# A change to a kernel

A Trainium2 kernel in raw Bass. Each change is traced through the code before it is run; then its result is given, and at the end why.

## The inputs

From the reference program:

~~~python
kernel_name = 'mk_rec_standalone_d1_rec_r8_5ce131'
_drawn_inputs = setup_inputs
def setup_inputs(seed: int=0):
    np.random.seed(seed)
    _w = jnp.asarray
    def _rec_inputs():
        import jax
        import jax.numpy as jnp
        _rk = jax.random.key(seed)
        r_inputs = -0.00171016 + 1.00035 * jax.random.normal(jax.random.fold_in(_rk, 1), (512, 40, 32), jnp.float32)
        return r_inputs
    r_inputs = _rec_inputs()
    def _L0_rec_setup():
        import jax, jax.numpy as jnp
        import numpy as np
        B, F0, K = (256, 40, 32)
        CIN_SIZE = [200, 200]
        def _cin(inputs, params):
            Bb, F0_, Kk = inputs.shape
            res = inputs
            outs = []
            for wq, wk, wv, cw in params:
                x0_wk = inputs * wk
                x0_wv = inputs * wv
                xi_wq = res * wq
                phi = jnp.einsum('bfk,bgk->bkfg', x0_wk, xi_wq)
                alpha = jax.nn.softmax(phi, axis=2)
                x = alpha * jnp.transpose(x0_wv, (0, 2, 1))[:, :, :, None]
                x = x.reshape(Bb, Kk, -1)
                out = jnp.einsum('bkc,cj->bjk', x, cw[0])
                outs.append(out)
                res = out
            cat = jnp.concatenate(outs, axis=1)
            return cat.sum(axis=-1)
        key = jax.random.key(seed)
        ks = jax.random.split(key, 1 + 4 * len(CIN_SIZE))
        field_num = [F0] + CIN_SIZE
        d = {'inputs': jax.random.normal(ks[0], (B, F0, K), dtype=jnp.float32)}
        for i in range(len(CIN_SIZE)):
            d[f'wq{i}'] = jax.random.normal(ks[1 + 4 * i], (1, field_num[i], K), dtype=jnp.float32) * 0.05
            d[f'wk{i}'] = jax.random.normal(ks[2 + 4 * i], (1, F0, K), dtype=jnp.float32) * 0.05
            d[f'wv{i}'] = jax.random.normal(ks[3 + 4 * i], (1, F0, K), dtype=jnp.float32) * 0.05
            lim = (6.0 / (F0 * field_num[i] + field_num[i + 1])) ** 0.5
            d[f'cw{i}'] = jax.random.uniform(ks[4 + 4 * i], (1, F0 * field_num[i], field_num[i + 1]), minval=-lim, maxval=lim, dtype=jnp.float32)
        return d
    _L0_rec_all = _L0_rec_setup()
    _L0_rec_in = {k: v for k, v in _L0_rec_all.items() if k in ('wq0', 'wk0', 'wv0', 'cw0', 'wq1', 'wk1', 'wv1', 'cw1')}
    del _L0_rec_all
    return {'r_inputs': r_inputs, 'L0_rec_wq0': _L0_rec_in['wq0'], 'L0_rec_wk0': _L0_rec_in['wk0'], 'L0_rec_wv0': _L0_rec_in['wv0'], 'L0_rec_cw0': _L0_rec_in['cw0'], 'L0_rec_wq1': _L0_rec_in['wq1'], 'L0_rec_wk1': _L0_rec_in['wk1'], 'L0_rec_wv1': _L0_rec_in['wv1'], 'L0_rec_cw1': _L0_rec_in['cw1']}
def setup_inputs(seed=0):
    import zlib
    import numpy as np
    out = dict(_drawn_inputs(seed))
    spreads = {}
    factors = {'L0_rec_wq0': 8.0, 'L0_rec_wk0': 8.0, 'L0_rec_wq1': 64.0, 'L0_rec_wk1': 64.0}
    for name, (base, spread) in spreads.items():
        noise = np.random.default_rng([zlib.crc32(name.encode()), seed]).standard_normal(out[name].shape)
        drawn = base * np.exp(spread * noise) if base else spread * noise
        out[name] = jnp.asarray(drawn.astype(out[name].dtype))
    for name, factor in factors.items():
        out[name] = (out[name] * factor).astype(out[name].dtype)
    return out
~~~

## The kernel

This version passes the check below.

~~~python
import concourse.bass as bass
from concourse import mybir
from contextlib import ExitStack
B, F, K, J = 512, 40, 32, 200
G = J
P = 128
TILES = B * K // P
BT = P // K
KH = 16
U = P // KH
FA, FB = 5, 8
GU = 4
NA = 6
C0 = F * F
CH0 = 124
NCH0 = -(-C0 // CH0)
C1, CH1 = F * G, 125
NCH1 = C1 // CH1
CHUNKS = FA * 2
ARG_BANK = [0, 1, 2, 0, 1, 2, 0, 1, 2, 1]
ARG_BACK = [4, 2, 4, 3, 3, 3, 3, 3, 3, 2]
A_LEAD, EW_LEAD, SB_LEAD = 4, 3, 2
EW_STEPS = 7
Q_STEPS, Q_CASTS = 5, 6
def cin_kernel(nc, x_rows, x_units, w_rows, wv_units, cw0, cw1, ident_d, diag_a, sum_f, bcast_k, sum_k, fb_mask, out):
    f32, bf16 = mybir.dt.float32, mybir.dt.bfloat16
    ALU, ACT, AX = mybir.AluOpType, mybir.ActivationFunctionType, mybir.AxisListType
    with ExitStack() as ctx:
        def sb(name, shape, dt=f32):
            return ctx.enter_context(nc.sbuf_tensor(name, shape, dt))
        def pb(name, shape):
            return ctx.enter_context(nc.psum_tensor(name, shape, f32))
        def sem(name):
            return ctx.enter_context(nc.semaphore(name))
        a_parts = nc.dram_tensor("a_parts", (3, P, TILES * F), bf16, kind="Internal").ap()
        q_parts = nc.dram_tensor("q_parts", (2, 5, P, G), bf16, kind="Internal").ap()
        z_dram = nc.dram_tensor("z_dram", (B, F, G), f32, kind="Internal").ap()
        xt0 = sb("xt0", [P, F])
        xu = sb("xu", [P, 2, U * FA])
        w_sb = sb("w_sb", [P, 5, G])
        wvu = sb("wvu", [P, 2, FA])
        wv_mask = sb("wv_mask", [P, 2, FA, FB])
        fbm = sb("fbm", [P, FB])
        cw0_sb = sb("cw0_sb", [P, NCH0, J])
        big = sb("big", [P, NCH1, J])
        ident = sb("ident", [P, P])
        dga = sb("dga", [P, KH], bf16)
        ones_f = sb("ones_f", [P, 32])
        bck = sb("bck", [P, GU, P])
        ones_k = sb("ones_k", [P, 32])
        amx = sb("amx", [P, TILES])
        amn = sb("amn", [P, TILES])
        E = sb("E", [P, 4, FA, GU * G])
        a_rep = sb("a_rep", [NA * KH, 2, U * FA, FB], bf16)
        a_diag = sb("a_diag", [P, 2, U * FA, KH, FB], bf16)
        q_st = sb("q_st", [P, 2, U, G], bf16)
        q_out = sb("q_out", [P, 2, 5, G], bf16)
        v_st = sb("v_st", [P, 2, U, FA, 32])
        rS = sb("rS", [P, G])
        zS = sb("zS", [P, 2, 2 * G])
        ks = sb("ks", [BT, J])
        s0 = sb("s0", [P, 2, 6, F])
        s0m = sb("s0m", [P, 2])
        arg0 = sb("arg0", [P, 2, C0])
        w0 = sb("w0", [P, C0])
        y0T = sb("y0T", [P, NCH0, P])
        o0 = sb("o0", [P, J])
        qf = sb("qf", [P, 3, G])
        bigf = big[:].rearrange("p c j -> p (c j)")
        NX = TILES * F
        a1 = bigf[:, 0:NX]
        xr = E[:].rearrange("p s a g -> p (s a g)")[:, 0:NX]
        a_hi = bigf[:, NX:NX + NX // 2].bitcast(bf16)
        a_md = bigf[:, NX + NX // 2:2 * NX].bitcast(bf16)
        a_lo = bigf[:, 2 * NX:2 * NX + NX // 2].bitcast(bf16)
        psA = pb("psA", [P, 3, 512])
        psS = pb("psS", [P, 512])
        psB = pb("psB", [P, 512])
        psZ = pb("psZ", [P, 512])
        psM = pb("psM", [P, 2, 512])
        loaded = sem("loaded")
        loaded_x = sem("loaded_x")
        loaded_x0 = sem("loaded_x0")
        loaded_w = sem("loaded_w")
        loaded_cw1 = sem("loaded_cw1")
        prep = sem("prep")
        a_split = sem("a_split")
        a_stored = sem("a_stored")
        mask_ready = sem("mask_ready")
        diag_zeroed = sem("diag_zeroed")
        a_loaded = sem("a_loaded")
        a_built = sem("a_built")
        v_built = sem("v_built")
        q_stored = sem("q_stored")
        q_loaded = sem("q_loaded")
        arg_done = sem("arg_done")
        exp_done = sem("exp_done")
        sum_done = sem("sum_done")
        recip_done = sem("recip_done")
        spread_done = sem("spread_done")
        norm_done = sem("norm_done")
        z_done = sem("z_done")
        z_copied = sem("z_copied")
        z_stored = [sem(f"z_stored{h}") for h in range(2)]
        ew_step = sem("ew_step")
        prod0 = sem("prod0")
        sum0_done = sem("sum0_done")
        arg0_done = sem("arg0_done")
        exp0_done = sem("exp0_done")
        recip0_done = sem("recip0_done")
        w0_done = sem("w0_done")
        y0_done = sem("y0_done")
        misc_done = sem("misc_done")
        misc_used = sem("misc_used")
        q_steps = sem("q_steps")
        q_casts = sem("q_casts")
        ks_stored = sem("ks_stored")
        z_loaded = [sem(f"z_loaded{n}") for n in range(2)]
        f_tr = sem("f_tr")
        f_cp = sem("f_cp")
        f_mm = sem("f_mm")
        f_out = sem("f_out")
        out_stored = sem("out_stored")
        block = ctx.enter_context(nc.Block())
        NLOOP = (TILES - 6) // 2
        def tiles_of(engine, body):
            for t in range(2):
                body(t, t, True, True, True, True, True)
            with engine.Fori(1, NLOOP) as pair:
                for s in range(2):
                    body(pair * 2 + s, s, True, True, True, True, True)
            for t in range(2 * NLOOP, TILES):
                body(t, t % 2, t + A_LEAD < TILES, t + EW_LEAD < TILES, t + SB_LEAD < TILES, t + 2 < TILES, t + 1 < TILES)
        N_CONST = 9
        @block.sync
        def _(sp):
            sp.dma_start(xt0[:], x_rows[:, 0:F]).then_inc(loaded_x0, 16)
            sp.dma_start(w_sb[:], w_rows).then_inc(loaded_w, 16)
            sp.dma_start(xr, x_rows).then_inc(loaded_x, 16)
            for dst, src in ((ident[:], ident_d), (dga[:], diag_a), (ones_f[:], sum_f), (bck[:], bcast_k), (ones_k[:], sum_k),
                             (fbm[:], fb_mask), (wvu[:], wv_units)):
                sp.dma_start(dst, src).then_inc(loaded, 16)
            sp.dma_start(cw0_sb[0:CH0, 0:NCH0 - 1, :], cw0[0:CH0 * (NCH0 - 1)].rearrange("(c p) j -> p c j", p=CH0)).then_inc(loaded, 16)
            sp.dma_start(cw0_sb[0:C0 - CH0 * (NCH0 - 1), NCH0 - 1, :], cw0[CH0 * (NCH0 - 1):C0]).then_inc(loaded, 16)
            sp.wait_ge(ew_step, 3)
            sp.dma_start(xt0[:], x_rows[:, F:2 * F]).then_inc(loaded_x0, 16)
            sp.wait_ge(a_split, 3)
            for n, part in enumerate((a_hi, a_md, a_lo)):
                sp.dma_start(a_parts[n], part).then_inc(a_stored, 16)
            sp.wait_ge(a_stored, 48)
            sp.dma_start(big[0:CH1], cw1.rearrange("(c p) j -> p c j", p=CH1)).then_inc(loaded_cw1, 16)
            def load_a(t, s, t_now=None):
                sp.dma_start(xu[:, s], x_units[:, bass.ds(t * U * FA, U * FA)]).then_inc(a_loaded, 16)
                for n, part in enumerate((0, 1, 2, 0, 1, 0)):
                    if n == 3 and t_now is not None:
                        sp.wait_ge(ks_stored, 16 * (t_now + 1))
                    src = a_parts[part, :, bass.ds(t * F, F)].rearrange("(u k) f -> k u f", k=KH)
                    sp.dma_start(a_rep[n * KH:(n + 1) * KH, s].rearrange("p (u a) b -> p u (a b)", u=U), src).then_inc(a_loaded, 16)
            def move_q(t, s):
                sp.wait_ge(q_casts, Q_CASTS * (t + 1))
                sp.dma_start(q_parts[s].rearrange("n p g -> p n g"), q_out[:, s]).then_inc(q_stored, 16)
                sp.wait_ge(q_stored, (t + 1) * 16)
                for n, part in enumerate((0, 0, 0, 1, 1, 2, 3, 4)):
                    src = q_parts[s, part].rearrange("(u k) g -> k u g", k=KH)
                    sp.dma_start(q_st[n * KH:(n + 1) * KH, s], src).then_inc(q_loaded, 16)
            def load_x0(T):
                sp.dma_start(xt0[:], x_rows[:, bass.ds(T * F, F)]).then_inc(loaded_x0, 16)
            load_a(0, 0)
            for T in range(2, A_LEAD + 1):
                if T == A_LEAD:
                    for n in range(SB_LEAD):
                        sp.wait_ge(misc_used, 6 * (n + 1))
                        sp.dma_start(out[n * BT:(n + 1) * BT, 0:J], ks[:]).then_inc(ks_stored, 16)
                        if n == 0:
                            move_q(0, 0)
                            sp.wait_ge(ks_stored, 16)
                sp.wait_ge(ew_step, EW_STEPS * (T - 1) + 3)
                load_x0(T)
            sp.wait_ge(a_built, 1)
            load_a(1, 1)
            def body(t, s, eA, eB, sbk, nx2, nxt):
                if nxt:
                    move_q(t + 1, 1 - s)
                if not (isinstance(t, int) and t == 0):
                    store_z(2 * t - 1, 0)
                if eA and not (isinstance(t, int) and t + A_LEAD + 1 >= TILES):
                    sp.wait_ge(ew_step, EW_STEPS * (t + A_LEAD) + 3)
                    load_x0(t + A_LEAD + 1)
                if nx2:
                    sp.wait_ge(a_built, t + 2)
                    load_a(t + 2, s, t)
                store_z(2 * t, 1)
                if sbk:
                    if not nx2:
                        sp.wait_ge(ks_stored, 16 * (t + 1))
                    sp.wait_ge(misc_used, 6 * (t + SB_LEAD + 1))
                    sp.dma_start(out[bass.ds((t + SB_LEAD) * BT, BT), 0:J], ks[:]).then_inc(ks_stored, 16)
            def store_z(i, h):
                sp.wait_ge(z_copied, i + 1)
                zd = z_dram[bass.ds(2 * i, 2)]
                for fa in range(FA):
                    row = 32 * fa if fa < 4 else 96 + FB
                    sp.dma_start(zd[:, fa * FB:(fa + 1) * FB, :].rearrange("b f g -> f b g"),
                                 zS[row:row + FB, h].rearrange("f (b g) -> f b g", b=2)).then_inc(z_stored[h], 16)
            tiles_of(sp, body)
            store_z(2 * TILES - 1, 0)
            sp.wait_ge(ks_stored, 16 * TILES)
            for h in range(2):
                sp.wait_ge(z_stored[h], 16 * FA * TILES)
            zb = E[:].rearrange("p (n s) a g -> p n (s a g)", n=2)
            for n in range(B // P):
                if n > 1:
                    sp.wait_ge(f_tr, (n - 1) * NCH1 // 4)
                sp.dma_start(zb[:, n % 2], z_dram[n * P:(n + 1) * P].rearrange("b f g -> b (f g)")).then_inc(z_loaded[n % 2], 16)
            for n in range(B // P):
                sp.wait_ge(f_out, n + 1)
                sp.dma_start(out[n * P:(n + 1) * P, J:2 * J], w0[:, n * J:(n + 1) * J]).then_inc(out_stored, 16)
            sp.wait_ge(out_stored, 16 * (B // P))
        @block.tensor
        def _(pe):
            def arg_chunk(n, c, hs, s):
                fa, p = divmod(c, 2)
                bank = ARG_BANK[c]
                if not (isinstance(n, int) and n == 0 and c < 3):
                    pe.wait_ge(exp_done, n * CHUNKS + c - ARG_BACK[c] + 1)
                for j in range(2):
                    u = GU * hs + 2 * p + j
                    mm = nc.tensor.matmul(psA[:, bank, j * G:(j + 1) * G], a_diag[:, s, u * FA + fa].rearrange("p k b -> p (k b)"),
                                          q_st[:, s, u, :], start=True, stop=True)
                mm.then_inc(arg_done, 1)
            def group_ready(n, t, hs):
                if hs == 0:
                    pe.wait_ge(q_loaded, 16 * 8 * (t + 1))
                    pe.wait_ge(a_built, t + 1)
            def sums(i, e):
                pe.wait_ge(exp_done, (i + 1) * CHUNKS)
                pe.wait_ge(recip_done, i)
                for fa in range(FA):
                    for u in range(GU):
                        mm = nc.tensor.matmul(psS[32 * u:32 * u + 32, 0:G], ones_f[:], E[:, e, fa, u * G:(u + 1) * G],
                                              start=fa == 0, stop=fa == FA - 1)
                mm.then_inc(sum_done, 1)
            def spread(i, p):
                pe.wait_ge(recip_done, i + 1)
                pe.wait_ge(norm_done, 2 * i + p)
                for j in range(2):
                    mm = nc.tensor.matmul(psB[:, j * G:(j + 1) * G], bck[:, 2 * p + j, :], rS[:], start=True, stop=True)
                mm.then_inc(spread_done, 1)
            def ksum(i, b, h, s, e):
                pe.wait_ge(norm_done, 2 * i + b + 1)
                if b == 0:
                    pe.wait_ge(z_copied, i)
                for kh in range(2):
                    u = 2 * b + kh
                    for fa in range(FA):
                        q = min(fa, 3)
                        mm = nc.tensor.matmul(psZ[32 * q:32 * q + 32, b * G:(b + 1) * G], v_st[:, s, GU * h + u, fa, :],
                                              E[:, e, fa, u * G:(u + 1) * G],
                                              start=kh == 0 and fa < 4, stop=kh == 1 and fa != 3)
                if b == 1:
                    mm.then_inc(z_done, 1)
            def misc_free(T, j):
                if not (isinstance(T, int) and 6 * T + j < 2):
                    pe.wait_ge(misc_used, 6 * T + j - 1)
            def l0_transpose(T, j):
                if j == 0:
                    pe.wait_ge(y0_done, T + 1)
                misc_free(T, j)
                for c in range(4 * j, min(4 * j + 4, NCH0)):
                    n = min(CH0, C0 - c * CH0)
                    mm = nc.tensor.transpose(psM[0:n, j % 2, (c % 4) * P:(c % 4 + 1) * P], w0[:, c * CH0:c * CH0 + n], ident[:])
                mm.then_inc(misc_done, 1)
            def l0_product(T, c0, c1):
                if c0 == 0:
                    misc_free(T, 4)
                pe.wait_ge(misc_used, 6 * T + min((c1 - 1) // 4, 3) + 1)
                for c in range(c0, c1):
                    n = min(CH0, C0 - c * CH0)
                    mm = nc.tensor.matmul(psM[:, 0, 0:J], y0T[0:n, c, :], cw0_sb[0:n, c, :], start=c == 0, stop=c == NCH0 - 1)
                if c1 == NCH0:
                    mm.then_inc(misc_done, 1)
            def l0_ksum(T):
                misc_free(T, 5)
                pe.wait_ge(misc_used, 6 * T + 5)
                nc.tensor.matmul(psM[0:32, 1, 0:J], ones_k[:], o0[:], start=True, stop=True).then_inc(misc_done, 1)
            def body(t, s, eA, eB, sbk, nx2, nxt):
                T = t + SB_LEAD
                for h in range(2):
                    i = 2 * t + h
                    prev = not (isinstance(i, int) and i == 0)
                    before = (1, 1 - s, 2 * (1 - s) + 1) if h == 0 else (0, s, 2 * s)
                    args = nxt or h == 0
                    nh, ns = 1 - h, s if h == 0 else 1 - s
                    def chunks(*cs):
                        if args:
                            for c in cs:
                                arg_chunk(i + 1, c, nh, ns)
                    if prev:
                        spread(i - 1, 0)
                    if h == 0:
                        chunks(0, 1)
                    sums(i, 2 * s + h)
                    if sbk and h == 1:
                        l0_product(T, 8, 11)
                    if h == 1:
                        if args:
                            group_ready(i + 1, t + 1, nh)
                        chunks(0, 1)
                    chunks(2, 3)
                    if sbk and h == 0:
                        l0_transpose(T, 0)
                        l0_transpose(T, 1)
                    if prev:
                        spread(i - 1, 1)
                    if sbk and h == 1:
                        l0_product(T, 11, NCH0)
                    chunks(4, 5)
                    if sbk and h == 0:
                        l0_transpose(T, 2)
                        l0_transpose(T, 3)
                    if prev:
                        ksum(i - 1, 0, *before)
                    chunks(6, 7)
                    if sbk and h == 0:
                        l0_product(T, 0, 4)
                    if sbk and h == 1:
                        l0_ksum(T)
                    if prev:
                        ksum(i - 1, 1, *before)
                    chunks(8, 9)
                    if sbk and h == 0:
                        l0_product(T, 4, 8)
            pe.wait_ge(loaded, 16 * N_CONST)
            for T in range(SB_LEAD):
                for j in range(4):
                    l0_transpose(T, j)
                l0_product(T, 0, NCH0)
                l0_ksum(T)
            group_ready(0, 0, 0)
            pe.wait_ge(diag_zeroed, 1)
            pe.wait_ge(v_built, 1)
            for c in range(CHUNKS):
                arg_chunk(0, c, 0, 0)
            def body_v(t, s, eA, eB, sbk, nx2, nxt):
                if nxt:
                    pe.wait_ge(v_built, t + 1)
                else:
                    pe.wait_ge(v_built, TILES)
                body(t, s, eA, eB, sbk, nx2, nxt)
            tiles_of(pe, body_v)
            last = 2 * TILES - 1
            spread(last, 0)
            spread(last, 1)
            ksum(last, 0, 1, (TILES - 1) % 2, last % 4)
            ksum(last, 1, 1, (TILES - 1) % 2, last % 4)
            zb = E[:].rearrange("p (n s) a g -> p n (s a g)", n=2)
            pe.wait_ge(loaded_cw1, 16)
            for n in range(B // P):
                pe.wait_ge(z_loaded[n % 2], 16 * (n // 2 + 1))
                def product(r):
                    pe.wait_ge(f_cp, n * NCH1 // 4 + r + 1)
                    for c in range(4 * r, 4 * r + 4):
                        mm = nc.tensor.matmul(psZ[:, 0:J], y0T[0:CH1, (c % 8), :], big[0:CH1, c, :], start=c == 0, stop=c == NCH1 - 1)
                    mm.then_inc(f_mm, 1)
                for r in range(NCH1 // 4):
                    m = n * NCH1 // 4 + r
                    if m >= 2:
                        pe.wait_ge(f_cp, m - 1)
                    for c in range(4 * r, 4 * r + 4):
                        mm = nc.tensor.transpose(psM[0:CH1, r % 2, (c % 4) * P:(c % 4 + 1) * P], zb[:, n % 2, c * CH1:(c + 1) * CH1], ident[:])
                    mm.then_inc(f_tr, 1)
                    if r == 0 and n:
                        pe.wait_ge(f_out, n)
                    if r:
                        product(r - 1)
                product(NCH1 // 4 - 1)
        @block.scalar
        def _(act):
            def exps(n, e, cs):
                for c in cs:
                    act.wait_ge(arg_done, n * CHUNKS + c + 1)
                    if c == 0 and not (isinstance(n, int) and n < 4):
                        act.wait_ge(z_done, n - 3)
                    nc.scalar.activation(E[:, e, c // 2, (c % 2) * 2 * G:(c % 2 + 1) * 2 * G], psA[:, ARG_BANK[c], 0:2 * G],
                                         ACT.Exp).then_inc(exp_done, 1)
            def exp0(T, s):
                act.wait_ge(arg0_done, T + 1)
                nc.scalar.activation(arg0[:, s], arg0[:, s], ACT.Exp).then_inc(exp0_done, 1)
            def chunk_copy(T, j):
                act.wait_ge(misc_done, 6 * T + j + 1)
                if j == 3:
                    nc.scalar.copy(y0T[0:C0 - CH0 * 12, 12, :], psM[0:C0 - CH0 * 12, 1, 0:P]).then_inc(misc_used, 1)
                else:
                    nc.scalar.copy(y0T[0:CH0, 4 * j:4 * j + 4, :].rearrange("p c n -> p (c n)"), psM[0:CH0, j % 2, :]).then_inc(misc_used, 1)
            def out_copy(T):
                act.wait_ge(misc_done, 6 * T + 5)
                if not (isinstance(T, int) and T == 0):
                    act.wait_ge(q_steps, Q_STEPS * (T - 1) + 1)
                nc.scalar.copy(o0[:], psM[:, 0, 0:J]).then_inc(misc_used, 1)
            def ks_copy(T, s):
                act.wait_ge(misc_done, 6 * T + 6)
                act.wait_ge(ks_stored, 16 * T)
                nc.scalar.copy(ks[:], psM[0:BT, 1, 0:J]).then_inc(misc_used, 1)
            def q_cast(T, s, step):
                q, m, r = (qf[:, n, :] for n in range(3))
                if step == 0:
                    act.wait_ge(q_steps, Q_STEPS * T + 1)
                    if not (isinstance(T, int) and T < 2):
                        act.wait_ge(q_stored, 16 * (T - 1))
                    nc.scalar.copy(q_out[:, s, 0, :], q).then_inc(q_casts, 1)
                    nc.scalar.activation(m, q, ACT.Copy, scale=amx[:, bass.ds(T, 1)]).then_inc(q_casts, 1)
                elif step == 1:
                    act.wait_ge(q_steps, Q_STEPS * T + 3)
                    nc.scalar.copy(q_out[:, s, 3, :], m).then_inc(q_casts, 1)
                    nc.scalar.copy(q_out[:, s, 1, :], r).then_inc(q_casts, 1)
                else:
                    act.wait_ge(q_steps, Q_STEPS * T + 5)
                    nc.scalar.copy(q_out[:, s, 4, :], m).then_inc(q_casts, 1)
                    nc.scalar.copy(q_out[:, s, 2, :], r).then_inc(q_casts, 1)
            def z_copy(i, h, n):
                act.wait_ge(z_done, i + 1)
                act.wait_ge(z_stored[h], 16 * FA * n)
                nc.scalar.copy(zS[:, h], psZ[:, 0:2 * G]).then_inc(z_copied, 1)
            def body(t, s, eA, eB, sbk, nx2, nxt):
                T = t + SB_LEAD
                for h in range(2):
                    i = 2 * t + h
                    args = nxt or h == 0
                    e = (2 * s + h + 1) % 4
                    def chunks(*cs):
                        if args:
                            exps(i + 1, e, cs)
                    chunks(0, 1, 2, 3)
                    if h == 0 and nxt:
                        q_cast(t + 1, 1 - s, 1)
                    if sbk and h == 0:
                        chunk_copy(T, 0)
                        chunk_copy(T, 1)
                    chunks(4, 5)
                    if sbk and h == 0:
                        chunk_copy(T, 2)
                        chunk_copy(T, 3)
                    if h == 0 and nxt:
                        q_cast(t + 1, 1 - s, 2)
                    if sbk and h == 1:
                        out_copy(T)
                    chunks(6, 7)
                    if eA and h == 1:
                        exp0(t + A_LEAD, s)
                    if sbk and h == 1:
                        ks_copy(T, s)
                    chunks(8, 9)
                    if sbk and h == 1:
                        q_cast(T, s, 0)
                    if not (isinstance(i, int) and i == 0):
                        z_copy(i - 1, h, t if h else t - 1)
            for T in range(A_LEAD):
                exp0(T, T % 2)
                if 1 <= T <= SB_LEAD:
                    for j in range(4):
                        chunk_copy(T - 1, j)
                    out_copy(T - 1)
                    ks_copy(T - 1, T - 1)
                    q_cast(T - 1, T - 1, 0)
                    if T == 1:
                        q_cast(0, 0, 1)
                        q_cast(0, 0, 2)
            exps(0, 0, range(CHUNKS))
            tiles_of(act, body)
            z_copy(2 * TILES - 1, 0, TILES - 1)
            for m in range(B // P * NCH1 // 4):
                act.wait_ge(f_tr, m + 1)
                if m >= 2:
                    act.wait_ge(f_mm, m - 1)
                nc.scalar.copy(y0T[0:CH1, 4 * (m % 2):4 * (m % 2) + 4, :].rearrange("p c n -> p (c n)"),
                               psM[0:CH1, m % 2, :]).then_inc(f_cp, 1)
        @block.gpsimd
        def _(pool):
            def build_a(t, s):
                pool.wait_ge(a_loaded, 16 * (NA + 1) * (t + 1))
                if not (isinstance(t, int) and t < 2):
                    pool.wait_ge(arg_done, 2 * CHUNKS * (t - 1))
                nc.gpsimd.tensor_tensor(a_diag[0:NA * KH, s],
                                        a_rep[:, s].unsqueeze(2).to_broadcast((NA * KH, U * FA, KH, FB)),
                                        dga[0:NA * KH].unsqueeze(1).unsqueeze(3).to_broadcast((NA * KH, U * FA, KH, FB)),
                                        ALU.mult).then_inc(a_built, 1)
            def build_v(t, s):
                pool.wait_ge(a_loaded, 16 * (NA + 1) * (t + 1))
                if not (isinstance(t, int) and t < 2):
                    pool.wait_ge(z_done, 2 * (t - 1))
                xt = xu[:, s].rearrange("p (b h a) -> p h b a", h=2, a=FA)
                vt = v_st[:, s].rearrange("p (b h) a c -> p h b a c", h=2)
                for kh in range(2):
                    for lo, hi, col in ((0, 4, 0), (4, 5, FB)):
                        last = nc.gpsimd.tensor_tensor(vt[:, kh, :, lo:hi, col:col + FB],
                                                       xt[:, kh, :, lo:hi].unsqueeze(3).to_broadcast((P, U // 2, hi - lo, FB)),
                                                       wv_mask[:, kh, lo:hi].unsqueeze(1).to_broadcast((P, U // 2, hi - lo, FB)), ALU.mult)
                last.then_inc(v_built, 1)
            def product0(T, s):
                pool.wait_ge(ew_step, EW_STEPS * T + 3)
                if not (isinstance(T, int) and T < 2):
                    pool.wait_ge(y0_done, T - 1)
                nc.gpsimd.tensor_tensor(arg0[:, s].rearrange("p (f g) -> p f g", f=F), s0[:, s, 0].unsqueeze(2).to_broadcast((P, F, F)),
                                        s0[:, s, 1].unsqueeze(1).to_broadcast((P, F, F)), ALU.mult).then_inc(prod0, 1)
            def weights0(T, s):
                pool.wait_ge(recip0_done, T + 1)
                if not (isinstance(T, int) and T == 0):
                    pool.wait_ge(misc_done, 6 * T - 2)
                nc.gpsimd.tensor_tensor(w0[:].rearrange("p (f g) -> p f g", f=F), s0[:, s, 2].unsqueeze(2).to_broadcast((P, F, F)),
                                        s0[:, s, 5].unsqueeze(1).to_broadcast((P, F, F)), ALU.mult).then_inc(w0_done, 1)
            def apply0(T, s):
                pool.wait_ge(w0_done, T + 1)
                nc.gpsimd.tensor_tensor(w0[:], arg0[:, s], w0[:], ALU.mult).then_inc(y0_done, 1)
            for T in range(A_LEAD):
                product0(T, T % 2)
                if T < EW_LEAD:
                    weights0(T, T % 2)
                    apply0(T, T % 2)
            pool.wait_ge(loaded, 16 * N_CONST)
            nc.gpsimd.memset(v_st[:], 0.0).then_inc(mask_ready, 1)
            for kh in range(2):
                nc.gpsimd.tensor_tensor(wv_mask[:, kh], wvu[:, kh].unsqueeze(2).to_broadcast((P, FA, FB)),
                                        fbm[:].unsqueeze(1).to_broadcast((P, FA, FB)), ALU.mult).then_inc(mask_ready, 1)
            for s in range(2):
                pool.wait_ge(mask_ready, 3 + s)
                nc.gpsimd.tensor_copy(a_diag[NA * KH:P, s], dga[NA * KH:P].unsqueeze(1).unsqueeze(3).to_broadcast(
                    (2 * KH, U * FA, KH, FB))).then_inc(mask_ready, 1)
            pool.wait_ge(mask_ready, 5)
            nc.gpsimd.sem_inc(diag_zeroed, 1)
            build_v(0, 0)
            build_a(0, 0)
            build_a(1, 1)
            def body(t, s, eA, eB, sbk, nx2, nxt):
                if eB:
                    weights0(t + EW_LEAD, 1 - s)
                    apply0(t + EW_LEAD, 1 - s)
                if eA:
                    product0(t + A_LEAD, s)
                if nxt:
                    build_v(t + 1, 1 - s)
                if nx2:
                    build_a(t + 2, s)
            tiles_of(pool, body)
        @block.vector
        def _(dve):
            def w(n, width):
                return w_sb[:, n, 0:width]
            v = nc.vector
            x3 = xr.rearrange("p (t f) -> p t f", f=F)
            a3 = a1.rearrange("p (t f) -> p t f", f=F)
            def prepare(step):
                if step == 0:
                    dve.wait_ge(loaded_x, 16)
                    v.tensor_tensor(a3, x3, w(3, F).unsqueeze(1).to_broadcast((P, TILES, F)), ALU.mult).then_inc(prep, 1)
                    dve.wait_ge(prep, 1)
                    v.tensor_copy(a_hi, a1).then_inc(a_split, 1)
                    v.tensor_reduce(amx[:], a3, AX.X, ALU.max).then_inc(prep, 1)
                elif step == 1:
                    v.tensor_reduce(amn[:], a3, AX.X, ALU.min).then_inc(prep, 1)
                    dve.wait_ge(a_split, 1)
                    dve.wait_ge(prep, 3)
                    v.tensor_tensor(a1, a1, a_hi, ALU.subtract).then_inc(prep, 1)
                elif step == 2:
                    dve.wait_ge(prep, 4)
                    v.tensor_copy(a_md, a1).then_inc(a_split, 1)
                    dve.wait_ge(a_split, 2)
                    v.tensor_tensor(a1, a1, a_md, ALU.subtract).then_inc(prep, 1)
                    dve.wait_ge(prep, 5)
                    v.tensor_copy(a_lo, a1).then_inc(a_split, 1)
            def ew_small(T, s):
                a0, q0, v0, m0, t0 = (s0[:, s, n] for n in range(5))
                dve.wait_ge(loaded_x0, 16 * (T + 1))
                v.tensor_tensor(a0, xt0[:], w(1, F), ALU.mult).then_inc(ew_step, 1)
                v.tensor_tensor(q0, xt0[:], w(0, F), ALU.mult).then_inc(ew_step, 1)
                v.tensor_tensor(v0, xt0[:], w(2, F), ALU.mult).then_inc(ew_step, 1)
                dve.wait_ge(ew_step, EW_STEPS * T + 3)
                v.tensor_reduce(s0m[:, 0:1], a0, AX.X, ALU.max).then_inc(ew_step, 1)
                v.tensor_reduce(s0m[:, 1:2], a0, AX.X, ALU.min).then_inc(ew_step, 1)
                dve.wait_ge(ew_step, EW_STEPS * T + 5)
                v.tensor_scalar(t0, q0, s0m[:, 0:1], None, ALU.mult).then_inc(ew_step, 1)
                dve.wait_ge(ew_step, EW_STEPS * T + 6)
                v.scalar_tensor_tensor(out=m0, in0=q0, scalar=s0m[:, 1:2], in1=t0, op0=ALU.mult, op1=ALU.max).then_inc(ew_step, 1)
            def ew_shift(T, s):
                dve.wait_ge(ew_step, EW_STEPS * T + 7)
                dve.wait_ge(prod0, T + 1)
                p3 = arg0[:, s].rearrange("p (f g) -> p f g", f=F)
                v.tensor_tensor(p3, p3, s0[:, s, 3].unsqueeze(1).to_broadcast((P, F, F)), ALU.subtract).then_inc(arg0_done, 1)
            def ew_sum(T, s):
                dve.wait_ge(exp0_done, T + 1)
                v.tensor_reduce(s0[:, s, 4], arg0[:, s].rearrange("p (f g) -> p g f", f=F), AX.X, ALU.add).then_inc(sum0_done, 1)
                dve.wait_ge(sum0_done, T + 1)
                v.reciprocal(s0[:, s, 5], s0[:, s, 4]).then_inc(recip0_done, 1)
            def q_stage(T, s, step):
                q, m, r = (qf[:, n, :] for n in range(3))
                at, casts = Q_STEPS * T, Q_CASTS * T
                if step == 0:
                    dve.wait_ge(misc_used, 6 * T + 5)
                    if not (isinstance(T, int) and T == 0):
                        dve.wait_ge(q_casts, casts)
                    v.tensor_tensor(q, o0[:], w(4, G), ALU.mult).then_inc(q_steps, 1)
                elif step == 1:
                    dve.wait_ge(q_casts, casts + 2)
                    v.scalar_tensor_tensor(out=m, in0=q, scalar=amn[:, bass.ds(T, 1)], in1=m, op0=ALU.mult, op1=ALU.max).then_inc(q_steps, 1)
                    v.tensor_tensor(r, q, q_out[:, s, 0, :], ALU.subtract).then_inc(q_steps, 1)
                else:
                    dve.wait_ge(q_casts, casts + 4)
                    v.tensor_tensor(m, m, q_out[:, s, 3, :], ALU.subtract).then_inc(q_steps, 1)
                    v.tensor_tensor(r, r, q_out[:, s, 1, :], ALU.subtract).then_inc(q_steps, 1)
            def recip(i):
                dve.wait_ge(sum_done, i + 1)
                dve.wait_ge(spread_done, 2 * i)
                v.reciprocal(rS[:], psS[:, 0:G]).then_inc(recip_done, 1)
            def normalise(i, p, e):
                dve.wait_ge(spread_done, 2 * i + p + 1)
                x = E[:, e, :, p * 2 * G:(p + 1) * 2 * G]
                v.tensor_tensor(x, x, psB[:, 0:2 * G].unsqueeze(1).to_broadcast((P, FA, 2 * G)), ALU.mult).then_inc(norm_done, 1)
            def body(t, s, eA, eB, sbk, nx2, nxt):
                A, X, Q = t + A_LEAD, t + EW_LEAD, t + SB_LEAD
                i = 2 * t
                prev = not (isinstance(t, int) and t == 0)
                if prev:
                    normalise(i - 1, 0, 2 * (1 - s) + 1)
                if eB:
                    ew_sum(X, 1 - s)
                if nxt:
                    q_stage(t + 1, 1 - s, 2)
                if prev:
                    normalise(i - 1, 1, 2 * (1 - s) + 1)
                recip(i)
                if eA:
                    ew_small(A, s)
                normalise(i, 0, 2 * s)
                if eA:
                    ew_shift(A, s)
                normalise(i, 1, 2 * s)
                if sbk:
                    q_stage(Q, s, 0)
                recip(i + 1)
                if sbk:
                    q_stage(Q, s, 1)
            for T in range(A_LEAD):
                if T == 0:
                    dve.wait_ge(loaded_w, 16)
                ew_small(T, T % 2)
                if T == 0:
                    prepare(0)
                ew_shift(T, T % 2)
                if T == 0:
                    prepare(1)
                if T < EW_LEAD:
                    ew_sum(T, T % 2)
                if T == 0:
                    prepare(2)
                if 1 <= T <= SB_LEAD:
                    q_stage(T - 1, T - 1, 0)
                    q_stage(T - 1, T - 1, 1)
                    if T == 1:
                        q_stage(0, 0, 2)
            tiles_of(dve, body)
            for p in range(2):
                normalise(2 * TILES - 1, p, (2 * TILES - 1) % 4)
            for n in range(B // P):
                dve.wait_ge(f_mm, (n + 1) * NCH1 // 4)
                v.tensor_copy(w0[:, n * J:(n + 1) * J], psZ[:, 0:J]).then_inc(f_out, 1)
def kernel(r_inputs, L0_rec_wq0, L0_rec_wk0, L0_rec_wv0, L0_rec_cw0, L0_rec_wq1, L0_rec_wk1, L0_rec_wv1, L0_rec_cw1):
    import numpy as np
    import ml_dtypes
    import concourse.bacc as bacc
    from concourse.bass_utils import run_bass_kernel_spmd
    x = np.asarray(r_inputs)
    c = np.ascontiguousarray
    rows = x.transpose(0, 2, 1).reshape(TILES, P, F)
    x_rows = c(rows.transpose(1, 0, 2).reshape(P, TILES * F))
    x_units = c(x.reshape(TILES, BT, FA, FB, 2, KH).transpose(5, 3, 0, 1, 4, 2).reshape(P, TILES * U * FA))
    w_rows = np.zeros((P, 5, G), np.float32)
    for n, wt in enumerate((L0_rec_wq0, L0_rec_wk0, L0_rec_wv0, L0_rec_wk1, L0_rec_wq1)):
        wt = np.asarray(wt)[0].T
        w_rows[:, n, :wt.shape[1]] = np.tile(wt, (BT, 1))
    wv_units = c(np.asarray(L0_rec_wv1)[0].reshape(FA, FB, 2, KH).transpose(3, 1, 2, 0).reshape(P, 2, FA))
    p = np.arange(P)
    ident = np.eye(P, dtype=np.float32)
    diag_a = (p[:, None] % KH == np.arange(KH)).astype(np.float32)
    diag_a[NA * KH:] *= -1
    sum_f = (p[:, None] // FB == np.arange(32) % KH).astype(np.float32)
    bcast_k = np.zeros((P, GU, P), np.float32)
    for u in range(GU):
        bcast_k[32 * u + p // FB, u, p] = 1
    sum_k = (p[:, None] // K == np.arange(32)).astype(np.float32)
    fb_mask = (p[:, None] % FB == np.arange(FB)).astype(np.float32)
    arrays = {
        "x_rows": x_rows, "x_units": x_units, "w_rows": w_rows, "wv_units": wv_units,
        "cw0": c(np.asarray(L0_rec_cw0)[0]), "cw1": c(np.asarray(L0_rec_cw1)[0]),
        "ident_d": ident, "diag_a": diag_a.astype(ml_dtypes.bfloat16), "sum_f": sum_f, "bcast_k": bcast_k,
        "sum_k": sum_k, "fb_mask": fb_mask,
    }
    nc = bacc.Bacc("TRN2", target_bir_lowering=False, num_devices=1)
    args = {n: nc.dram_tensor(n, a.shape, mybir.dt.from_np(a.dtype), kind="ExternalInput").ap() for n, a in arrays.items()}
    out = nc.dram_tensor("out", (B, 2 * J), mybir.dt.float32, kind="ExternalOutput").ap()
    cin_kernel(nc, *args_in_order(args), out)
    r = run_bass_kernel_spmd(nc, [arrays], core_ids=[0])
    return r.results[0]["out"]
def args_in_order(args):
    return [args[n] for n in ("x_rows", "x_units", "w_rows", "wv_units", "cw0", "cw1", "ident_d", "diag_a", "sum_f",
                              "bcast_k", "sum_k", "fb_mask")]
~~~

## The check

Each version is built for the chip and then run in the instruction-level simulator with its race detector on. The run must end, and the outputs must be finite and agree with the reference within bounds. A version can fail by a data race, a semaphore race, a deadlock, NaN or inf, wrong values, a read of memory that it has not written, or a refusal by the build. The simulator fills memory that was never written with NaN and refuses most reads of bytes that still belong to an earlier tile.

## Change 1, to the kernel above

~~~diff
--- before.py
+++ after.py
@@ -10,7 +10,9 @@
 U = P // KH
 FA, FB = 5, 8
 GU = 4
-NA = 6
+A_TERMS = (0, 0, 0, -1, -1, 1, 1, 2)
+Q_TERMS = (0, 1, 2, 3, 4, 0, 1, 0)
+TERMS = 8
 C0 = F * F
 CH0 = 124
 NCH0 = -(-C0 // CH0)
@@ -32,8 +34,8 @@
             return ctx.enter_context(nc.psum_tensor(name, shape, f32))
         def sem(name):
             return ctx.enter_context(nc.semaphore(name))
-        a_parts = nc.dram_tensor("a_parts", (3, P, TILES * F), bf16, kind="Internal").ap()
-        q_parts = nc.dram_tensor("q_parts", (2, 5, P, G), bf16, kind="Internal").ap()
+        a_parts = nc.dram_tensor("a_parts", (P, TERMS, TILES * F), bf16, kind="Internal").ap()
+        q_parts = nc.dram_tensor("q_parts", (2, P, TERMS, G), bf16, kind="Internal").ap()
         z_dram = nc.dram_tensor("z_dram", (B, F, G), f32, kind="Internal").ap()
         xt0 = sb("xt0", [P, F])
         xu = sb("xu", [P, 2, U * FA])
@@ -51,7 +53,7 @@
         amx = sb("amx", [P, TILES])
         amn = sb("amn", [P, TILES])
         E = sb("E", [P, 4, FA, GU * G])
-        a_rep = sb("a_rep", [NA * KH, 2, U * FA, FB], bf16)
+        a_rep = sb("a_rep", [P, 2, U * FA, FB], bf16)
         a_diag = sb("a_diag", [P, 2, U * FA, KH, FB], bf16)
         q_st = sb("q_st", [P, 2, U, G], bf16)
         q_out = sb("q_out", [P, 2, 5, G], bf16)
@@ -72,6 +74,7 @@
         xr = E[:].rearrange("p s a g -> p (s a g)")[:, 0:NX]
         a_hi = bigf[:, NX:NX + NX // 2].bitcast(bf16)
         a_md = bigf[:, NX + NX // 2:2 * NX].bitcast(bf16)
+        minus = E[:].rearrange("p s a g -> p (s a g)")[:, NX:NX + NX // 2].bitcast(bf16)
         a_lo = bigf[:, 2 * NX:2 * NX + NX // 2].bitcast(bf16)
         psA = pb("psA", [P, 3, 512])
         psS = pb("psS", [P, 512])
@@ -87,7 +90,6 @@
         a_split = sem("a_split")
         a_stored = sem("a_stored")
         mask_ready = sem("mask_ready")
-        diag_zeroed = sem("diag_zeroed")
         a_loaded = sem("a_loaded")
         a_built = sem("a_built")
         v_built = sem("v_built")
@@ -144,25 +146,22 @@
             sp.dma_start(cw0_sb[0:C0 - CH0 * (NCH0 - 1), NCH0 - 1, :], cw0[CH0 * (NCH0 - 1):C0]).then_inc(loaded, 16)
             sp.wait_ge(ew_step, 3)
             sp.dma_start(xt0[:], x_rows[:, F:2 * F]).then_inc(loaded_x0, 16)
-            sp.wait_ge(a_split, 3)
-            for n, part in enumerate((a_hi, a_md, a_lo)):
-                sp.dma_start(a_parts[n], part).then_inc(a_stored, 16)
-            sp.wait_ge(a_stored, 48)
+            sp.wait_ge(a_split, 4)
+            for n, part in enumerate(A_TERMS):
+                src = minus if part < 0 else (a_hi, a_md, a_lo)[part]
+                sp.dma_start(a_parts[:, n], src).then_inc(a_stored, 16)
+            sp.wait_ge(a_stored, 16 * TERMS)
             sp.dma_start(big[0:CH1], cw1.rearrange("(c p) j -> p c j", p=CH1)).then_inc(loaded_cw1, 16)
-            def load_a(t, s, t_now=None):
+            def load_a(t, s):
                 sp.dma_start(xu[:, s], x_units[:, bass.ds(t * U * FA, U * FA)]).then_inc(a_loaded, 16)
-                for n, part in enumerate((0, 1, 2, 0, 1, 0)):
-                    if n == 3 and t_now is not None:
-                        sp.wait_ge(ks_stored, 16 * (t_now + 1))
-                    src = a_parts[part, :, bass.ds(t * F, F)].rearrange("(u k) f -> k u f", k=KH)
-                    sp.dma_start(a_rep[n * KH:(n + 1) * KH, s].rearrange("p (u a) b -> p u (a b)", u=U), src).then_inc(a_loaded, 16)
+                sp.dma_start(a_rep[:, s].rearrange("p (u a) b -> p u (a b)", u=U),
+                             a_parts[:, :, bass.ds(t * F, F)].rearrange("(u k) n f -> (k n) u f", k=KH)).then_inc(a_loaded, 16)
             def move_q(t, s):
                 sp.wait_ge(q_casts, Q_CASTS * (t + 1))
-                sp.dma_start(q_parts[s].rearrange("n p g -> p n g"), q_out[:, s]).then_inc(q_stored, 16)
-                sp.wait_ge(q_stored, (t + 1) * 16)
-                for n, part in enumerate((0, 0, 0, 1, 1, 2, 3, 4)):
-                    src = q_parts[s, part].rearrange("(u k) g -> k u g", k=KH)
-                    sp.dma_start(q_st[n * KH:(n + 1) * KH, s], src).then_inc(q_loaded, 16)
+                for a, b, n in ((0, 5, 0), (0, 2, 5), (0, 1, 7)):
+                    sp.dma_start(q_parts[s, :, n:n + b - a], q_out[:, s, a:b]).then_inc(q_stored, 16)
+                sp.wait_ge(q_stored, 48 * (t + 1))
+                sp.dma_start(q_st[:, s], q_parts[s].rearrange("(u k) n g -> (k n) u g", k=KH)).then_inc(q_loaded, 16)
             def load_x0(T):
                 sp.dma_start(xt0[:], x_rows[:, bass.ds(T * F, F)]).then_inc(loaded_x0, 16)
             load_a(0, 0)
@@ -176,9 +175,13 @@
                             sp.wait_ge(ks_stored, 16)
                 sp.wait_ge(ew_step, EW_STEPS * (T - 1) + 3)
                 load_x0(T)
-            sp.wait_ge(a_built, 1)
+            sp.wait_ge(a_loaded, 32)
             load_a(1, 1)
+            sp.wait_ge(a_loaded, 64)
             def body(t, s, eA, eB, sbk, nx2, nxt):
+                if nx2:
+                    sp.wait_ge(v_built, t + 1)
+                    load_a(t + 2, s)
                 if nxt:
                     move_q(t + 1, 1 - s)
                 if not (isinstance(t, int) and t == 0):
@@ -186,19 +189,18 @@
                 if eA and not (isinstance(t, int) and t + A_LEAD + 1 >= TILES):
                     sp.wait_ge(ew_step, EW_STEPS * (t + A_LEAD) + 3)
                     load_x0(t + A_LEAD + 1)
-                if nx2:
-                    sp.wait_ge(a_built, t + 2)
-                    load_a(t + 2, s, t)
-                store_z(2 * t, 1)
+                store_z(2 * t, 1, t if nx2 else None)
                 if sbk:
-                    if not nx2:
-                        sp.wait_ge(ks_stored, 16 * (t + 1))
                     sp.wait_ge(misc_used, 6 * (t + SB_LEAD + 1))
                     sp.dma_start(out[bass.ds((t + SB_LEAD) * BT, BT), 0:J], ks[:]).then_inc(ks_stored, 16)
-            def store_z(i, h):
+            def store_z(i, h, t=None):
                 sp.wait_ge(z_copied, i + 1)
                 zd = z_dram[bass.ds(2 * i, 2)]
                 for fa in range(FA):
+                    if fa == 1 and t is not None:
+                        sp.wait_ge(a_loaded, 32 * (t + 3))
+                    if fa == 2 and t is not None:
+                        sp.wait_ge(ks_stored, 16 * (t + 2))
                     row = 32 * fa if fa < 4 else 96 + FB
                     sp.dma_start(zd[:, fa * FB:(fa + 1) * FB, :].rearrange("b f g -> f b g"),
                                  zS[row:row + FB, h].rearrange("f (b g) -> f b g", b=2)).then_inc(z_stored[h], 16)
@@ -230,7 +232,7 @@
                 mm.then_inc(arg_done, 1)
             def group_ready(n, t, hs):
                 if hs == 0:
-                    pe.wait_ge(q_loaded, 16 * 8 * (t + 1))
+                    pe.wait_ge(q_loaded, 16 * (t + 1))
                     pe.wait_ge(a_built, t + 1)
             def sums(i, e):
                 pe.wait_ge(exp_done, (i + 1) * CHUNKS)
@@ -306,14 +308,14 @@
                         if args:
                             group_ready(i + 1, t + 1, nh)
                         chunks(0, 1)
+                    if sbk and h == 1:
+                        l0_product(T, 11, NCH0)
                     chunks(2, 3)
                     if sbk and h == 0:
                         l0_transpose(T, 0)
                         l0_transpose(T, 1)
                     if prev:
                         spread(i - 1, 1)
-                    if sbk and h == 1:
-                        l0_product(T, 11, NCH0)
                     chunks(4, 5)
                     if sbk and h == 0:
                         l0_transpose(T, 2)
@@ -337,7 +339,6 @@
                 l0_product(T, 0, NCH0)
                 l0_ksum(T)
             group_ready(0, 0, 0)
-            pe.wait_ge(diag_zeroed, 1)
             pe.wait_ge(v_built, 1)
             for c in range(CHUNKS):
                 arg_chunk(0, c, 0, 0)
@@ -406,7 +407,7 @@
                 if step == 0:
                     act.wait_ge(q_steps, Q_STEPS * T + 1)
                     if not (isinstance(T, int) and T < 2):
-                        act.wait_ge(q_stored, 16 * (T - 1))
+                        act.wait_ge(q_stored, 48 * (T - 1))
                     nc.scalar.copy(q_out[:, s, 0, :], q).then_inc(q_casts, 1)
                     nc.scalar.activation(m, q, ACT.Copy, scale=amx[:, bass.ds(T, 1)]).then_inc(q_casts, 1)
                 elif step == 1:
@@ -477,15 +478,15 @@
         @block.gpsimd
         def _(pool):
             def build_a(t, s):
-                pool.wait_ge(a_loaded, 16 * (NA + 1) * (t + 1))
+                pool.wait_ge(a_loaded, 32 * (t + 1))
                 if not (isinstance(t, int) and t < 2):
                     pool.wait_ge(arg_done, 2 * CHUNKS * (t - 1))
-                nc.gpsimd.tensor_tensor(a_diag[0:NA * KH, s],
-                                        a_rep[:, s].unsqueeze(2).to_broadcast((NA * KH, U * FA, KH, FB)),
-                                        dga[0:NA * KH].unsqueeze(1).unsqueeze(3).to_broadcast((NA * KH, U * FA, KH, FB)),
+                nc.gpsimd.tensor_tensor(a_diag[:, s],
+                                        a_rep[:, s].unsqueeze(2).to_broadcast((P, U * FA, KH, FB)),
+                                        dga[:].unsqueeze(1).unsqueeze(3).to_broadcast((P, U * FA, KH, FB)),
                                         ALU.mult).then_inc(a_built, 1)
             def build_v(t, s):
-                pool.wait_ge(a_loaded, 16 * (NA + 1) * (t + 1))
+                pool.wait_ge(a_loaded, 32 * (t + 1))
                 if not (isinstance(t, int) and t < 2):
                     pool.wait_ge(z_done, 2 * (t - 1))
                 xt = xu[:, s].rearrange("p (b h a) -> p h b a", h=2, a=FA)
@@ -521,14 +522,9 @@
             for kh in range(2):
                 nc.gpsimd.tensor_tensor(wv_mask[:, kh], wvu[:, kh].unsqueeze(2).to_broadcast((P, FA, FB)),
                                         fbm[:].unsqueeze(1).to_broadcast((P, FA, FB)), ALU.mult).then_inc(mask_ready, 1)
-            for s in range(2):
-                pool.wait_ge(mask_ready, 3 + s)
-                nc.gpsimd.tensor_copy(a_diag[NA * KH:P, s], dga[NA * KH:P].unsqueeze(1).unsqueeze(3).to_broadcast(
-                    (2 * KH, U * FA, KH, FB))).then_inc(mask_ready, 1)
-            pool.wait_ge(mask_ready, 5)
-            nc.gpsimd.sem_inc(diag_zeroed, 1)
+            pool.wait_ge(mask_ready, 3)
+            build_a(0, 0)
             build_v(0, 0)
-            build_a(0, 0)
             build_a(1, 1)
             def body(t, s, eA, eB, sbk, nx2, nxt):
                 if eB:
@@ -546,6 +542,7 @@
             def w(n, width):
                 return w_sb[:, n, 0:width]
             v = nc.vector
+            v.memset(minus, -1.0).then_inc(a_split, 1)
             x3 = xr.rearrange("p (t f) -> p t f", f=F)
             a3 = a1.rearrange("p (t f) -> p t f", f=F)
             def prepare(step):
@@ -557,13 +554,13 @@
                     v.tensor_reduce(amx[:], a3, AX.X, ALU.max).then_inc(prep, 1)
                 elif step == 1:
                     v.tensor_reduce(amn[:], a3, AX.X, ALU.min).then_inc(prep, 1)
-                    dve.wait_ge(a_split, 1)
+                    dve.wait_ge(a_split, 2)
                     dve.wait_ge(prep, 3)
                     v.tensor_tensor(a1, a1, a_hi, ALU.subtract).then_inc(prep, 1)
                 elif step == 2:
                     dve.wait_ge(prep, 4)
                     v.tensor_copy(a_md, a1).then_inc(a_split, 1)
-                    dve.wait_ge(a_split, 2)
+                    dve.wait_ge(a_split, 3)
                     v.tensor_tensor(a1, a1, a_md, ALU.subtract).then_inc(prep, 1)
                     dve.wait_ge(prep, 5)
                     v.tensor_copy(a_lo, a1).then_inc(a_split, 1)
@@ -620,6 +617,8 @@
                 prev = not (isinstance(t, int) and t == 0)
                 if prev:
                     normalise(i - 1, 0, 2 * (1 - s) + 1)
+                if nxt:
+                    q_stage(t + 1, 1 - s, 1)
                 if eB:
                     ew_sum(X, 1 - s)
                 if nxt:
@@ -636,8 +635,6 @@
                 if sbk:
                     q_stage(Q, s, 0)
                 recip(i + 1)
-                if sbk:
-                    q_stage(Q, s, 1)
             for T in range(A_LEAD):
                 if T == 0:
                     dve.wait_ge(loaded_w, 16)
@@ -653,8 +650,8 @@
                     prepare(2)
                 if 1 <= T <= SB_LEAD:
                     q_stage(T - 1, T - 1, 0)
-                    q_stage(T - 1, T - 1, 1)
                     if T == 1:
+                        q_stage(0, 0, 1)
                         q_stage(0, 0, 2)
             tiles_of(dve, body)
             for p in range(2):
@@ -679,8 +676,7 @@
     wv_units = c(np.asarray(L0_rec_wv1)[0].reshape(FA, FB, 2, KH).transpose(3, 1, 2, 0).reshape(P, 2, FA))
     p = np.arange(P)
     ident = np.eye(P, dtype=np.float32)
-    diag_a = (p[:, None] % KH == np.arange(KH)).astype(np.float32)
-    diag_a[NA * KH:] *= -1
+    diag_a = (p[:, None] // TERMS == np.arange(KH)).astype(np.float32)
     sum_f = (p[:, None] // FB == np.arange(32) % KH).astype(np.float32)
     bcast_k = np.zeros((P, GU, P), np.float32)
     for u in range(GU):
~~~

### Trace

1. The diff in order.
- Constants: `NA` goes, and `A_TERMS`, `Q_TERMS` and `TERMS = 8` arrive.
- DRAM: `a_parts` becomes (P, 8, 5120) and `q_parts` becomes (2, P, 8, G).
- SBUF: `a_rep` goes from 96 to 128 partitions. `minus` aliases E floats 5120..7679.
- `diag_zeroed` is removed.
- SP: eight `a_parts` stores, `load_a` with 2 DMAs, and `move_q` with 3 stores and 1 load. `load_a(t+2)` moves to the body start behind `v_built`. New `a_loaded` and `ks_stored` waits sit inside `store_z`.
- PE: `q_loaded` counts by 16, `l0_product(T, 11, NCH0)` moves earlier, and the `diag_zeroed` wait goes.
- ACT: the `q_stored` wait is scaled by 48.
- Pool: `build_a` covers 128 partitions, the diagonal prefill goes, and `build_a(0)` precedes `build_v(0)`.
- DVE: memset of `minus`, `a_split` waits up by one, and `q_stage` step 1 moves to the next body.
- Host: `diag_a` becomes p // 8 == k.

2. Do the terms still pair up? The old pairs were hi·q0, md·q0, lo·q0, hi·q1, md·q1, hi·q2, −q3, −q4. The new ones, n = 0..7, are hi·q0, hi·q1, hi·q2, −q3, −q4, md·q0, md·q1, lo·q0. The set is the same. The triples (0,5,0), (0,2,5), (0,1,7) put q0..q4 in slots 0..4, q0,q1 in 5,6 and q0 in 7, which equals `Q_TERMS`. `Q_TERMS` itself is unused.

3. Partition layout. `(k n)` gives p = 8k+n for both `a_rep` and `q_st`, and `diag_a` selects k = p // 8. The contraction then sums n for each k. In `a_parts` the k step is 8·5120 and the n step 5120, so the pair merges to 128 steps of 5120. In `q_parts` it is 8G and G, which also merges. The SBUF side takes partitions from dim 0 only, as the Trainium skill's SBUF page requires. Element counts agree: 128·8·40 and 128·8·200.

4. `minus`: TILES = 128, so NX = 5120 and the view has 2560 floats = 5120 bf16, matching `a_parts[:, n]`. E has 16000 floats per partition, and `xr` ends at 5119, so the load of `xr` does not touch it. Could an exp overwrite it before the DMA reads it? Floats 5120..7679 lie in E slot 1 (4000..7999), first written by `exps(1, 1, ...)`. Those need `arg_done` above 10, behind PE's `a_built` ≥ 1, behind `a_loaded` ≥ 32, and SP issues `load_a(0)` only after `sp.wait_ge(a_stored, 16 * TERMS)`. That chain closes it.

5. `a_split` counts: memset 1, `a_hi` 2, `a_md` 3, `a_lo` 4, all on DVE in that order. The DVE waits are 2 and 3, and SP waits 4. The cw1 load over `big` still follows all 128 of `a_stored`, eight stores of 16.

6. `a_loaded`: can a later load help meet an earlier wait? `load_a(0)` makes 32 and SP waits 32; `load_a(1)` makes 64 and SP waits 64. Body 0 issues `load_a(2)`, and in `store_z(0, 1, 0)` at fa == 1 SP waits 96 before body 1 issues `load_a(3)`. At t = 60 the wait is 32·63, with loads 0..62 issued. At t = 125 it is 32·128; bodies 126 and 127 load nothing. Every Pool wait 32(t+1) therefore has one meaning.

7. Write after read on `a_rep[s]` and `xu[s]`. `load_a(t+2, s)` follows `v_built` ≥ t+1. For t = 0 Pool issues `build_a(0)` and then `build_v(0)`. For t = 1 `build_a(1)` precedes body 0's `build_v(1)`. For t ≥ 2 `build_a(t)` is in Pool body t−2 and `build_v(t)` in body t−1. Is the older read finished when `v_built` rises? The Trainium skill's GPSIMD page says completion joins all eight cores, and each core starts N+1 only after its own share of N. So all shares of `build_a(t)` are over.

8. Prefill removal: who writes `a_diag` rows 96..127 now? `build_a` does, over all 128 partitions, with `dga` behind `loaded` ≥ 144. PE waits `a_built` ≥ t+1. `wv_mask` and the zeroed `v_st` are behind `mask_ready` ≥ 3 (memset plus two products), before `build_v(0)`. The operands keep one dtype and one start partition.

9. `q_stored`: 48 per tile. SP waits 48(t+1) after each trio, so ACT's 48(T−1) means exactly tiles 0..T−2 are stored, and slot T−2 of `q_out` is free. Could `q_parts[s]` or `q_st[s]` be overwritten while in use? `move_q(t+1)` waits `q_casts` 6(t+2). The last casts come in ACT body t after exps of group 2t+1, whose arguments follow PE's `q_loaded` ≥ 16(t+1). The slot's earlier load is tile t−1's, with value 16t, and its matmuls are over too. The same chain keeps successive `q_loaded` increments apart.

10. `q_stage` step 1 moved. Counts stay 1, 3, 5 per tile. The prologue does step 0 of tile 1, and body 0 does its step 1. At t = 60 DVE waits `q_casts` 6·61+2, incremented at the end of ACT body 59 after chunk 9 of group 120. Could that need DVE body 60? PE needs `norm_done` and `recip_done` up to group 118; body 59 of DVE supplies them. ACT's step 1 cast then waits `q_steps` 5·61+3, which DVE gives after `normalise(119, 0)`, and that needs only `spread(119, 0)` at PE body 60's head. Last use: t = 126 handles tile 127. No cycle appears. For the moved step the earlier uses of `m` and `r` are covered by `casts+2` and the step 0 wait on `casts`.

11. SP order: does the wait `v_built` ≥ t+1 at the body head block itself? `build_v(t)` in Pool body t−1 needs `load_a(t)`, transposes for tile t+1 in PE body t−1 h = 0, `ew_small(t+3)` whose x0 was loaded in SP body t−2, and `z_done` 2(t−1). All lie before SP body t. For t = 0 the wait needs only `load_a(0)` and the prologue.

12. `ks_stored` ≥ 16(t+2) in body t: stores issued are 2 from the prologue plus t, so t+2 in all. At t = 125 it is 127 of 127; `sbk` and `nx2` are the same condition, and body 125 makes the 128th store.

13. PE move: chunks 11..12 of `l0_product` need `misc_used` 6T+4, given by ACT in h = 0. They write psM bank 0 only; ACT reads that bank after `misc_done` 6T+5. The accumulation in bank 0 is not interrupted, since `chunks` write psA.

14. Weighing: no fault was found. The riskiest new access is the DMA into `a_rep[:, s]` and `xu[:, s]` at the body head, closed by `sp.wait_ge(v_built, t + 1)` with the Pool order `build_a` before `build_v`. The next riskiest is the `minus` alias, closed by the `a_stored` wait. The forecast is a pass.

Verdict before the run: it passes the check (chance of passing: 88 in 100).

### Result

The version passed the check.

## Why change 1 passed

A near version failed with a data race:

~~~text
RaceCondition: Single-core race (core 0)
READ(wv_mask) without proper synchronization with prior op WRITE(wv_mask) which is Pool instruction #17, but this READ is only synchronized with Pool instructions through #13.
Prior Instruction I-4585 :  PL TensorTensor out=[dt.float32@wv_mask_set:[[80, 128], [1, 40]]] in=[dt.float32@wvu_set:[[10, 128], [1, 5], [0, 8]], dt.float32@fbm_set:[[8, 128], [0, 5], [1, 8]]] op=AluOpType.mult  update:S[mask_ready]++1
[cut]
~~~

From that version to this one:

~~~diff
--- before.py
+++ after.py
@@ -523,6 +523,7 @@
                 nc.gpsimd.tensor_tensor(wv_mask[:, kh], wvu[:, kh].unsqueeze(2).to_broadcast((P, FA, FB)),
                                         fbm[:].unsqueeze(1).to_broadcast((P, FA, FB)), ALU.mult).then_inc(mask_ready, 1)
+            pool.wait_ge(mask_ready, 3)
+            build_a(0, 0)
             build_v(0, 0)
-            build_a(0, 0)
             build_a(1, 1)
             def body(t, s, eA, eB, sbk, nx2, nxt):
@@ -617,4 +618,6 @@
                 if prev:
                     normalise(i - 1, 0, 2 * (1 - s) + 1)
+                if nxt:
+                    q_stage(t + 1, 1 - s, 1)
                 if eB:
                     ew_sum(X, 1 - s)
@@ -633,6 +636,4 @@
                     q_stage(Q, s, 0)
                 recip(i + 1)
-                if sbk:
-                    q_stage(Q, s, 1)
             for T in range(A_LEAD):
                 if T == 0:
@@ -650,6 +651,6 @@
                 if 1 <= T <= SB_LEAD:
                     q_stage(T - 1, T - 1, 0)
-                    q_stage(T - 1, T - 1, 1)
                     if T == 1:
+                        q_stage(0, 0, 1)
                         q_stage(0, 0, 2)
             tiles_of(dve, body)
~~~

The easiest break lies in Pool's prologue. Two products write `wv_mask`, and `build_v(0, 0)` reads it.

In the earlier kernel the prefill loop of `a_diag` stood between them. Its `pool.wait_ge(mask_ready, 3 + s)` and `pool.wait_ge(mask_ready, 5)` covered the memset of `v_st` (1) and both products (3). Change 1 removes that loop and its waits. `pool.wait_ge(mask_ready, 3)` puts the cover back.

The near version lacks that line. `build_v(0, 0)` then waits only on `a_loaded`, which says nothing of `wv_mask`. The message names the write, I-4585, Pool #17, with `mask_ready` as its update, and a read synchronized only through #13. The read is cut off; it is likely the first product of `build_v(0, 0)`.

The message fits this rule: a Pool read of a Pool write needs a wait or an explicit drain, program order not being enough. The Trainium skill's GPSIMD page is narrower: the hazard is a read of partitions that a different core wrote. Here both operands start at partition 0, so by the page each core reads only what it wrote, yet the simulator's race detector still requires a wait or an explicit drain. Neither version was run on a chip.

The same hunk puts `build_a(0, 0)` before `build_v(0, 0)`. With the near order, `v_built` ≥ 1 would let `load_a(2, 0)` overwrite `a_rep` before `build_a(0, 0)` had read it. The near version carries that second hazard too, but the printed message does not report it.

The trace in hindsight. The forecast was right. Step 8 decided it: `wv_mask` and the zeroed `v_st` are behind `mask_ready` ≥ 3, which is 1 memset plus 2 products, before `build_v(0)`. It did not say that the removed prefill had carried this cover. Step 7 adds the order of `build_a` and `build_v` that makes `v_built` stand for both readers of the loaded slot. The recounts hold: 32·63 at t = 60, 32·128 at t = 125, 16·127 for `ks_stored`, 6·61+2 for `q_casts`. The pass settles, for the simulator, the `minus` alias in E, the moved `q_stage` step and the `v_built` wait. No step rested on left-out lines.

To carry over. When a block of Pool setup is removed, list the waits inside it and check which later Pool reads they also covered. When a load is gated on one consumer's semaphore and the slot's readers are compute on one engine, check that every other reader of the slot is issued before that consumer.
